# Second attention phase: layer-norm statistics of batches 2 to 7 shared between the scalar and vector engines in the opening step

A Trainium2 kernel in raw Bass, reviewed for correctness before it was run.

## The reference

~~~python
import numpy as np
import jax
import jax.numpy as jnp
def _softmax(x, axis=-1):
    return jax.nn.softmax(x, axis=axis)
def _gelu(x):
    return jax.nn.gelu(x, approximate=True)
def _silu(x):
    return jax.nn.silu(x)
def _sigmoid(x):
    return jax.nn.sigmoid(x)
def _layernorm(x, axis=-1, eps=1e-05):
    m = jnp.mean(x, axis=axis, keepdims=True)
    v = jnp.var(x, axis=axis, keepdims=True)
    return (x - m) / jnp.sqrt(v + eps)
def _scatter_add(tgt, idx, src, axis=0):
    return tgt.at[idx].add(src)
def _segment_sum(src, seg, n):
    return jax.ops.segment_sum(src, seg, n)
kernel_name = 'mk_adj_ffn_d2_adj_r2_04e87b'
def setup_inputs(seed: int=0):
    np.random.seed(seed)
    _w = jnp.asarray
    def _rec_inputs():
        import jax
        import jax.numpy as jnp
        _gk = jax.random.key(seed)
        x = -0.0005207 + 1.001 * jax.random.normal(jax.random.fold_in(_gk, 1), (8, 1024, 128), jnp.float32)
        _a = jax.random.bernoulli(jax.random.fold_in(_gk, 2), 0.0078125, (8, 1024, 1024))
        adj = _a.astype(jnp.int32)
        return (x, adj)
    x, adj = _rec_inputs()
    def _L0_gnn_setup():
        import jax, jax.numpy as jnp
        import numpy as np
        B, N, F = (4, 1024, 128)
        NEG = -9000000000000000.0
        key = jax.random.key(seed)
        k1, k2, k3, k4 = jax.random.split(key, 4)
        x = jax.random.normal(k1, (B, N, F), dtype=jnp.float32)
        adj = jax.random.randint(k2, (B, N, N), 0, 2, dtype=jnp.int32)
        W = jax.random.normal(k3, (F, F), dtype=jnp.float32) * 0.07
        a = jax.random.normal(k4, (2 * F, 1), dtype=jnp.float32) * 0.07
        return {'x': x, 'adj': adj, 'W': W, 'a': a}
    _L0_gnn_all = _L0_gnn_setup()
    _L0_gnn_in = {k: v for k, v in _L0_gnn_all.items() if k in ('W', 'a')}
    del _L0_gnn_all
    def _L0_ffn_setup():
        import jax, jax.numpy as jnp
        import numpy as np
        E = 8
        K = 2
        D = 128
        H = 256
        DOUT = 128
        EPS = 1e-05
        key = jax.random.key(seed)
        ks = jax.random.split(key, 9)
        s = 0.02
        return {'x': jax.random.normal(ks[0], (4, 4096, D), jnp.float32), 'gamma': 1.0 + 0.05 * jax.random.normal(ks[1], (D,), jnp.float32), 'beta': 0.05 * jax.random.normal(ks[2], (D,), jnp.float32), 'Wr': 0.01 * jax.random.normal(ks[3], (D, E), jnp.float32), 'br': jnp.zeros((E,), jnp.float32), 'W1': s * jax.random.normal(ks[4], (E, D, H), jnp.float32), 'b1': s * jax.random.normal(ks[5], (E, H), jnp.float32), 'W2': s * jax.random.normal(ks[6], (E, H, DOUT), jnp.float32), 'b2': s * jax.random.normal(ks[7], (E, DOUT), jnp.float32)}
    _L0_ffn_all = _L0_ffn_setup()
    _L0_ffn_in = {k: v for k, v in _L0_ffn_all.items() if k in ('gamma', 'beta', 'Wr', 'br', 'W1', 'b1', 'W2', 'b2')}
    del _L0_ffn_all
    def _L1_gnn_setup():
        import jax, jax.numpy as jnp
        import numpy as np
        B, N, D_IN, D_OUT, H = (8, 512, 128, 128, 8)
        HD = D_OUT // H
        ALPHA = 0.2
        key = jax.random.key(seed)
        k1, k2, k3, k4 = jax.random.split(key, 4)
        h = jax.random.normal(k1, (B, N, D_IN), dtype=jnp.float32)
        adj_mask = jax.random.randint(k2, (B, N, N), 0, 2, dtype=jnp.int64)
        idx = jnp.arange(N)
        adj_mask = adj_mask.at[:, idx, idx].set(1)
        lim_W = float(np.sqrt(6.0 / (D_IN + D_OUT)))
        W = jax.random.uniform(k3, (D_IN, D_OUT), minval=-lim_W, maxval=lim_W, dtype=jnp.float32)
        lim_a = float(np.sqrt(6.0 / (2 * HD + 1)))
        a = jax.random.uniform(k4, (2 * HD,), minval=-lim_a, maxval=lim_a, dtype=jnp.float32)
        return {'h': h, 'adj_mask': adj_mask, 'W': W, 'a': a}
    _L1_gnn_all = _L1_gnn_setup()
    _L1_gnn_in = {k: v for k, v in _L1_gnn_all.items() if k in ('W', 'a')}
    del _L1_gnn_all
    def _L1_ffn_setup():
        import jax, jax.numpy as jnp
        import numpy as np
        TOP_K = 2
        LN_EPS = 1e-05
        key = jax.random.key(seed)
        ks = jax.random.split(key, 8)
        B, S, D, E, H = (16, 512, 128, 8, 512)
        x = jax.random.normal(ks[0], (B, S, D), dtype=jnp.float32)
        Wr = jax.random.normal(ks[1], (D, E), dtype=jnp.float32) * 0.1
        br = jnp.zeros((E,), dtype=jnp.float32)
        ln_g = jnp.ones((E, D), dtype=jnp.float32)
        ln_b = jnp.zeros((E, D), dtype=jnp.float32)
        W1 = jax.random.normal(ks[2], (E, D, H), dtype=jnp.float32) * (1.0 / np.sqrt(D))
        b1 = jnp.zeros((E, H), dtype=jnp.float32)
        W2 = jax.random.normal(ks[3], (E, H, D), dtype=jnp.float32) * (1.0 / np.sqrt(H))
        b2 = jnp.zeros((E, D), dtype=jnp.float32)
        return {'x': x, 'Wr': Wr, 'br': br, 'ln_g': ln_g, 'ln_b': ln_b, 'W1': W1, 'b1': b1, 'W2': W2, 'b2': b2}
    _L1_ffn_all = _L1_ffn_setup()
    _L1_ffn_in = {k: v for k, v in _L1_ffn_all.items() if k in ('Wr', 'br', 'ln_g', 'ln_b', 'W1', 'b1', 'W2', 'b2')}
    del _L1_ffn_all
    return {'x': x, 'adj': adj, 'L0_gnn_W': _L0_gnn_in['W'], 'L0_gnn_a': _L0_gnn_in['a'], 'L0_ffn_gamma': _L0_ffn_in['gamma'], 'L0_ffn_beta': _L0_ffn_in['beta'], 'L0_ffn_Wr': _L0_ffn_in['Wr'], 'L0_ffn_br': _L0_ffn_in['br'], 'L0_ffn_W1': _L0_ffn_in['W1'], 'L0_ffn_b1': _L0_ffn_in['b1'], 'L0_ffn_W2': _L0_ffn_in['W2'], 'L0_ffn_b2': _L0_ffn_in['b2'], 'L1_gnn_W': _L1_gnn_in['W'], 'L1_gnn_a': _L1_gnn_in['a'], 'L1_ffn_Wr': _L1_ffn_in['Wr'], 'L1_ffn_br': _L1_ffn_in['br'], 'L1_ffn_ln_g': _L1_ffn_in['ln_g'], 'L1_ffn_ln_b': _L1_ffn_in['ln_b'], 'L1_ffn_W1': _L1_ffn_in['W1'], 'L1_ffn_b1': _L1_ffn_in['b1'], 'L1_ffn_W2': _L1_ffn_in['W2'], 'L1_ffn_b2': _L1_ffn_in['b2']}
def reference(x, adj, L0_gnn_W, L0_gnn_a, L0_ffn_gamma, L0_ffn_beta, L0_ffn_Wr, L0_ffn_br, L0_ffn_W1, L0_ffn_b1, L0_ffn_W2, L0_ffn_b2, L1_gnn_W, L1_gnn_a, L1_ffn_Wr, L1_ffn_br, L1_ffn_ln_g, L1_ffn_ln_b, L1_ffn_W1, L1_ffn_b1, L1_ffn_W2, L1_ffn_b2):
    import jax
    import jax.numpy as jnp
    def _L0_gnn_ref(x, adj, W, a):
        import jax, jax.numpy as jnp
        import numpy as np
        B, N, F = (4, 1024, 128)
        NEG = -9000000000000000.0
        h = jnp.einsum('bnf,fg->bng', x, W)
        f_src = h @ a[:F, 0]
        f_dst = h @ a[F:, 0]
        e = jax.nn.relu(f_src[:, :, None] + f_dst[:, None, :])
        att = jnp.where(adj > 0, e, NEG)
        att = jax.nn.softmax(att, axis=2)
        h_prime = jnp.einsum('bnm,bmf->bnf', att, h)
        return jax.nn.elu(h_prime)
    def _L0_ffn_ref(x, gamma, beta, Wr, br, W1, b1, W2, b2):
        import jax, jax.numpy as jnp
        import numpy as np
        E = 8
        K = 2
        D = 128
        H = 256
        DOUT = 128
        EPS = 1e-05
        mu = jnp.mean(x, axis=-1, keepdims=True)
        var = jnp.mean(jnp.square(x - mu), axis=-1, keepdims=True)
        xn = (x - mu) * jax.lax.rsqrt(var + EPS) * gamma + beta
        logits = jnp.einsum('bsd,de->bse', xn, Wr) + br
        top_vals, top_idx = jax.lax.top_k(logits, K)
        w = jax.nn.softmax(top_vals, axis=-1)
        w_full = jnp.einsum('bsk,bske->bse', w, jax.nn.one_hot(top_idx, E, dtype=w.dtype))
        y = jnp.zeros(x.shape[:-1] + (DOUT,), x.dtype)
        for e in range(E):
            h = jax.nn.gelu(jnp.einsum('bsd,dh->bsh', xn, W1[e]) + b1[e], approximate=False)
            y_e = jnp.einsum('bsh,hd->bsd', h, W2[e]) + b2[e]
            y = y + y_e * w_full[..., e, None]
        return y
    def _L1_gnn_ref(h, adj_mask, W, a):
        import jax, jax.numpy as jnp
        import numpy as np
        B, N, D_IN, D_OUT, H = (8, 512, 128, 128, 8)
        HD = D_OUT // H
        ALPHA = 0.2
        b, n, _ = h.shape
        Wh = (h @ W).reshape(b, n, H, HD).transpose(0, 2, 1, 3)
        a1, a2 = (a[:HD], a[HD:])
        e1 = jnp.einsum('bhnd,d->bhn', Wh, a1)
        e2 = jnp.einsum('bhnd,d->bhn', Wh, a2)
        e = e1[:, :, :, None] + e2[:, :, None, :]
        mask = adj_mask[:, None, :, :] == 0
        e = jnp.where(mask, -jnp.inf, e)
        e = jnp.where(e >= 0, e, ALPHA * e)
        attn = jax.nn.softmax(e, axis=-1)
        h_prime = jnp.einsum('bhij,bhjd->bhid', attn, Wh)
        return h_prime.transpose(0, 2, 1, 3).reshape(b, n, D_OUT)
    def _L1_ffn_ref(x, Wr, br, ln_g, ln_b, W1, b1, W2, b2):
        import jax, jax.numpy as jnp
        import numpy as np
        TOP_K = 2
        LN_EPS = 1e-05
        B, S, D = x.shape
        N = B * S
        xt = x.reshape(N, D)
        logits = xt @ Wr + br
        probs = jax.nn.softmax(logits, axis=-1)
        top_p, top_idx = jax.lax.top_k(probs, TOP_K)
        weights = top_p / top_p.sum(axis=-1, keepdims=True)
        mu = xt.mean(axis=-1, keepdims=True)
        var = ((xt - mu) ** 2).mean(axis=-1, keepdims=True)
        xn = (xt - mu) * jax.lax.rsqrt(var + LN_EPS)
        xe = xn[None, :, :] * ln_g[:, None, :] + ln_b[:, None, :]
        h = jax.nn.gelu(jnp.einsum('end,edh->enh', xe, W1) + b1[:, None, :], approximate=False)
        y = jnp.einsum('enh,ehd->end', h, W2) + b2[:, None, :]
        y_tok = jnp.transpose(y, (1, 0, 2))
        sel = jnp.take_along_axis(y_tok, top_idx[:, :, None], axis=1)
        out = (weights[:, :, None] * sel).sum(axis=1)
        return out.reshape(B, S, D)
    x = x + _L0_gnn_ref(_layernorm(x, axis=-1), adj, L0_gnn_W, L0_gnn_a)
    x = x + _L0_ffn_ref(_layernorm(x, axis=-1), L0_ffn_gamma, L0_ffn_beta, L0_ffn_Wr, L0_ffn_br, L0_ffn_W1, L0_ffn_b1, L0_ffn_W2, L0_ffn_b2)
    x = x + _L1_gnn_ref(_layernorm(x, axis=-1), adj, L1_gnn_W, L1_gnn_a)
    x = x + _L1_ffn_ref(_layernorm(x, axis=-1), L1_ffn_Wr, L1_ffn_br, L1_ffn_ln_g, L1_ffn_ln_b, L1_ffn_W1, L1_ffn_b1, L1_ffn_W2, L1_ffn_b2)
    return x
_drawn_inputs = setup_inputs
def setup_inputs(seed=0):
    import zlib
    import numpy as np
    out = dict(_drawn_inputs(seed))
    spreads = {'L0_ffn_br': (0.0, 0.1),
     'L1_ffn_br': (0.0, 0.1),
     'L1_ffn_ln_g': (1.0, 0.2),
     'L1_ffn_ln_b': (0.0, 0.1),
     'L1_ffn_b1': (0.0, 0.1),
     'L1_ffn_b2': (0.0, 0.1)}
    factors = {'L0_ffn_gamma': 4.993, 'L0_ffn_beta': 3.989, 'L0_ffn_b1': 3.936}
    for name, (base, spread) in spreads.items():
        noise = np.random.default_rng([zlib.crc32(name.encode()), seed]).standard_normal(out[name].shape)
        drawn = base * np.exp(spread * noise) if base else spread * noise
        out[name] = jnp.asarray(drawn.astype(out[name].dtype))
    for name, factor in factors.items():
        out[name] = (out[name] * factor).astype(out[name].dtype)
    return out
~~~

## The kernel before

This version passed the check below.

Parts that the change does not touch are left out, as marked.

~~~python
import concourse.bass as bass
from concourse import mybir
from contextlib import ExitStack
P = 128
B, N, D = 8, 1024, 128
NT = N // P
HALF = N // 2
EPS = 1e-5
FP32, FP32R, BF16 = mybir.dt.float32, mybir.dt.float32r, mybir.dt.bfloat16
FP8, I32, U32 = mybir.dt.float8e4, mybir.dt.int32, mybir.dt.uint32
ALU = mybir.AluOpType
ACT = mybir.ActivationFunctionType
AX = mybir.AxisListType
def wait(eng, s, v):
    if not isinstance(v, int) or v > 0:
        eng.wait_ge(s, v)
def hold(eng, *waits):
    for s, v in waits:
        wait(eng, s, v)
    eng.nop(nofuse=True)
RW = 144
TB = 256
TT = TB // P
NB = B * N * 2 // TB + 7
ES = B * N + TB
DUMMY = 8 * ES
ROWS = DUMMY + TB
SKIP = 1 << 20
E = 8
NR = 12
EXW = 256 // P + 2 + D
MOST = B * N // TB
# ... lines 33 to 35 left out
def router(nc, sb, sem, K, L, px, Wr, br, W1, b1, W2, b2, gamma, beta, RB, ex, padt, G, over, tb):
    last = L == 1
    H = W1.shape[2]
    HB = H // P
    EX = HB + 2 + D
    x_sb, ident, tab = K["x"], K["ident"], K["tab"]
    rows_d, pk_d = K["xs_dram"], K["pk_dram"][L]
    S = lambda n: sem(f"r{L}_{n}")
    T = lambda n, s, d: sb(f"r{L}_{n}", s, d)
# ... lines 45 to 349 left out
def phase_blocks(nc, sb, pb, sem, K, L, Wr, br, W1, b1, W2, b2, gamma, beta):
    H = W1.shape[2]
    HB = H // P
    EX = HB + 2 + D
    NM = NB * HB
    AHEAD, SKEW, GS, XB, WB, YB, TR = 3, 3, 6, 16, 8, 6, 4
# ... lines 356 to 358 left out
    S = lambda n: sem(f"f{L}_{n}")
    T = lambda n, s, d: sb(f"f{L}_{n}", s, d)
# ... lines 361 to 382 left out
    with nc.Block() as block:
        @block.sync
        def _(sp):
# ... lines 386 to 398 left out
            for b in range(B if last else 0):
                wait(sp, s_add, 2 * (b - 1))
                sp.dma_start(yb[:, b % 2, :, :, :], y_d[b * N:(b + 1) * N, :, :].rearrange("(t p) k d -> p t k d", p=P)).then_inc(s_yl[b % 2], 16)
                if b:
                    sp.wait_ge(s_add, 2 * b)
                    sp.dma_start(K["out"][:, (b - 1) * NT:b * NT, :], x_sb[:, (b - 1) * NT:b * NT, :]).then_inc(s_out, 16)
            if last:
                sp.wait_ge(s_add, 2 * B)
                sp.dma_start(K["out"][:, (B - 1) * NT:B * NT, :], x_sb[:, (B - 1) * NT:B * NT, :]).then_inc(s_out, 16)
                sp.wait_ge(s_out, 16 * B)
        @block.gpsimd
        def _(pool):
            for i in range(NB):
                pool.wait_ge(s_ysc, i + 1)
                for r in range(TT):
                    pool.indirect_dma_start(y_d.rearrange("n k d -> (n k) d"), bass.IndirectOffsetOnAxis(ap=Xb[:, i % XB, r, D:D + 1].bitcast(U32), axis=0),
                                            ys[:, i % YB, r, :], None, bounds_check=2 * B * N - 1, oob_is_err=False).then_inc(s_ys[i % YB], 16)
        @block.vector
        def _(dve):
# ... lines 418 to 442 left out
            for b in range(B if last else 0):
                dve.wait_ge(s_yl[b % 2], 16 * (b // 2 + 1))
                xb = x_sb[:, b * NT:(b + 1) * NT, :]
                dve.tensor_tensor(xb, xb, yb[:, b % 2, :, 0, :], ALU.add).then_inc(s_add, 1)
                dve.wait_ge(s_add, 2 * b + 1)
                dve.tensor_tensor(xb, xb, yb[:, b % 2, :, 1, :], ALU.add).then_inc(s_add, 1)
        @block.tensor
        def _(pe):
            def transpose_block(i):
                pe.wait_ge(s_X[i % XB], 16 * (i // XB + 1))
                wait(pe, s_XT, 2 * (i - 1))
                for r in range(TT):
                    ins = pe.transpose(xps[i % 2][:, r * P:(r + 1) * P], Xb[:, i % XB, r, 0:D], ident[:, :])
                ins.then_inc(s_xp, 1)
            def hidden(m):
                i, k = m // HB, m % HB
# ... lines 459 to 484 left out
        def _(act):
            def split_x(i):
                act.wait_ge(s_xp, i + 1)
                act.wait_ge(s_W[i % WB], 16 * (i // WB + 1))
                scale, bias = ex[:, i % WB, HB:HB + 1], ex[:, i % WB, HB + 1:HB + 2]
                wait(act, s_h, (i - TR + 1) * HB)
                act.activation(XTh[:, i % TR, :], xps[i % 2][:, :], ACT.Identity, scale=scale, bias=bias).then_inc(s_XT, 1)
                wait(act, s_XTl, i - 1)
                act.activation(XTf[:, i % 2, :], xps[i % 2][:, :], ACT.Identity, scale=scale, bias=bias).then_inc(s_XT, 1)
            def split_w(i):
                act.wait_ge(s_W[i % WB], 16 * (i // WB + 1))
                wait(act, s_h, (i - TR + 1) * HB)
                act.activation(w1h[:, i % TR, :], w1[:, i % WB, :], ACT.Copy).then_inc(s_wh, 1)
            for i in range(AHEAD):
                split_w(i)
                split_x(i)
            for m in range(NM):
                i, k = m // HB, m % HB
                act.wait_ge(s_h, m + 1)
                wait(act, s_y, m - GS + 1)
                act.activation(g[:, m % GS, :], hps[m % 4][:, :], ACT.Gelu, bias=ex[:, i % WB, k:k + 1]).then_inc(s_g, 1)
                if k == 0 and i + AHEAD < NB:
                    split_x(i + AHEAD)
                if k == HB // 2 and i + AHEAD < NB:
                    split_w(i + AHEAD)
def phase_gat0(nc, sb, pb, sem, K, x_dram, adj, W, a, layer, matrices):
# ... lines 511 to 517 left out
    V = sb("V", [P, 2, NT, D + 1], FP32)
# ... lines 519 to 529 left out
    F = sb("F", [P, 2, NT], FP32)
    Wext = sb("Wext", [P, D + 2], FP32)
    WT = sb("WT", [P, D], FP32)
# ... lines 533 to 546 left out
    HG = [(0, 3), (3, 3), (6, 2)]
    out = [pb(f"attout{i}", [P, 512], FP32) for i in range(3)]
    CE = D + 2
    scratch = raw[:, :, :].rearrange("p t j -> p (t j)").bitcast(FP32)
    R = router(nc, sb, sem, K, 0, sbc, *layer, RB=2,
               ex=att[:, :, :, :].rearrange("p s t d -> p (s t d)")[:, 0:E * EXW].rearrange("p (e w) -> p e w", w=EXW),
               padt=scratch[:, 0:TT * RW].rearrange("p (r w) -> p r w", w=RW),
               G=scratch[:, N:N + 2 * NB * (E - 1)].rearrange("p (k n e) -> p k n e", k=2, e=E - 1),
# ... lines 555 to 575 left out
    LAST, END = B - 1, B
# ... lines 577 to 579 left out
    with nc.Block() as block:
        @block.sync
        def _(sp):
            def load(c):
                for t in range(NT):
                    wait(sp, s_clip, (c - 1) * NT + t + 1)
                    sp.dma_start(raw[:, t, :], adj_v[bass.ds(c, 1), t, :, :].rearrange("o p j -> (o p) j")).then_inc(s_raw[t], 16)
            sp.dma_start(x_sb[:, 0:NT, :], x_v[:, 0:NT, :]).then_inc(s_x0, 16)
            sp.dma_start(Wext[:, 0:D], W).then_inc(s_w, 16)
            sp.dma_start(a2[:, 0:1], a[0:D, :]).then_inc(s_w, 16)
            sp.dma_start(a2[:, 1:2], a[D:2 * D, :]).then_inc(s_w, 16)
            load(0)
            sp.dma_start(x_sb[:, NT:B * NT, :], x_v[:, NT:B * NT, :]).then_inc(s_xr, 16)
            R.sp_setup(sp)
            def pack(L):
# ... lines 595 to 618 left out
        def _(pool):
# ... lines 620 to 623 left out
            def deviation(c):
                pool.wait_ge(s_var, c + 1)
                pool.tensor_tensor(rstd[:, :, :], mv[:, :, 1:2], powc[:, :, :], ALU.pow).then_inc(s_rstd, 1)
            def step(b, r, q, done, work, prepare):
                if b == -1:
# ... lines 629 to 662 left out
        def _(dve):
# ... lines 664 to 670 left out
            def weights(b, s, hf):
# ... lines 672 to 675 left out
                ins.then_inc(s_Pt[hf], 1)
            def moments(c):
                xt = lambda t: x_sb[:, bass.ds(c * NT + t, 1), :].rearrange("p o d -> p (o d)")
                for t in range(NT):
# ... lines 680 to 682 left out
                for t in range(NT):
                    ins = dve.bn_aggr(mv[:, t, :], stats[:, t, :])
                ins.then_inc(s_m, 1)
                dve.wait_ge(s_m, c + 1)
                dve.tensor_scalar(mv[:, :, 1:2], mv[:, :, 1:2], EPS, None, ALU.add).then_inc(s_var, 1)
            def normalise(c):
                xt = lambda t: x_sb[:, bass.ds(c * NT + t, 1), :].rearrange("p o d -> p (o d)")
                dve.wait_ge(s_rstd, c + 1)
                wait(dve, s_xp, c * 2)
                for t in range(NT):
                    ins = dve.tensor_scalar(xl[:, t, :], xt(t), mv[:, t, 0:1], rstd[:, t, :], ALU.subtract, ALU.mult)
                    if t % 4 == 3:
                        ins.then_inc(s_xl, 1)
            def clip_adj(c, hf):
                for t in range(4 * hf, 4 * hf + 4):
# ... lines 698 to 700 left out
            def largest(c):
                dve.wait_ge(s_V, c * 3 + 3)
                dve.reduce_max(dmax[:, 0:1], dcol[:, :], AX.X).then_inc(s_dm, 1)
                dve.wait_ge(s_dm, c + 1)
                dve.tensor_scalar(diag[:, :], ident[:, :], dmax[:, 0:1], None, ALU.mult).then_inc(s_dg, 1)
                wait(dve, s_hs, c)
                dve.reduce_sum(vsum[:, :], V[:, c % 2, :, 0:D].rearrange("p t d -> p d t"), AX.X).then_inc(s_vs, 1)
            def collect_largest(c):
                dve.wait_ge(s_mx, c + 1)
                dve.reduce_max(dmax[:, 1:2], misc[:, 2 * P:3 * P], AX.X).then_inc(s_dM, 1)
                dve.wait_ge(s_dM, c + 1)
                dve.tensor_scalar(ndmax[:, :], dmax[:, 1:2], -1.0, None, ALU.mult).then_inc(s_nd, 1)
            def finish(b, s, g):
                t0, n = HG[g]
                d = out[g][:, 0:n * (D + 1)].rearrange("p (t c) -> p t c", c=D + 1)[:, :, D]
                dve.wait_ge(s_out, b * NT + t0 + n)
                dve.tensor_scalar(lone[:, t0:t0 + n], d, 0.0, None, ALU.is_equal).then_inc(s_den, 1)
                dve.wait_ge(s_den, b * 6 + 2 * g + 1)
                dve.scalar_tensor_tensor(den[:, t0:t0 + n], lone[:, t0:t0 + n], float(N), d, ALU.mult, ALU.add).then_inc(s_den, 1)
# ... lines 720 to 723 left out
            def update(b, s):
# ... lines 725 to 730 left out
                dve.wait_ge(s_full, b + 1)
                dve.tensor_scalar(neg[:, :, :], att[:, s, :, :], 0.0, None, ALU.min).then_inc(s_neg, 1)
                xb = x_sb[:, bass.ds(b * NT, NT), :].rearrange("p t d -> p (t d)")
                dve.scalar_tensor_tensor(xb, att[:, s, :, :].rearrange("p t d -> p (t d)"), 0.0, xb, ALU.max, ALU.add).then_inc(s_up, 1)
# ... lines 735 to 806 left out
        def _(pe):
# ... lines 808 to 828 left out
            def project(c, f, part):
                if part < 2:
                    g = part
                    if g == 0:
                        wait(pe, s_hsum, c)
                        wait(pe, s_dM, c)
                    pe.wait_ge(s_xl, c * 2 + g + 1)
                    wait(pe, s_xT, c * 2 + g)
                    for t in range(4):
                        ins = pe.transpose(misc[:, t * P:(t + 1) * P], xl[:, g * 4 + t, :], ident[:, :])
                    ins.then_inc(s_xp, 1)
                elif part < 5:
                    g = part - 2
                    t0, n = HG[g]
                    pe.wait_ge(s_xT, c * 2 + 2)
                    wait(pe, s_V, c * 3 + g)
                    for t in range(n):
                        ins = pe.matmul(misc[:, t * CE:(t + 1) * CE], xT[:, (t0 + t) * P:(t0 + t + 1) * P], Wext[:, :], start=True, stop=True)
                    ins.then_inc(s_hp, 1)
                elif part == 5:
                    wait(pe, s_u, c * 3)
# ... lines 850 to 854 left out
                    for hf in range(2):
                        pe.matmul(sbc[hf][:, :], Wsrc[:, :], xT[:, hf * HALF:(hf + 1) * HALF], start=True, stop=True).then_inc(s_sbc, 1)
                else:
                    pe.wait_ge(s_vs, c + 1)
# ... lines 859 to 900 left out
        def _(act):
# ... lines 902 to 909 left out
            def evacuate_xT(c, g):
                act.wait_ge(s_xp, c * 2 + g + 1)
                wait(act, s_sbc, c * 2)
                act.activation(xT[:, g * 512:(g + 1) * 512], misc[:, :], ACT.Copy).then_inc(s_xT, 1)
            def values(c, f, g):
                t0, n = HG[g]
                act.wait_ge(s_hp, c * 3 + g + 1)
                hv = misc[:, 0:n * CE].rearrange("p (t c) -> p t c", c=CE)
                act.activation(V[:, f, t0:t0 + n, 0:D], hv[:, :, 0:D], ACT.Copy)
                act.activation(dcol[:, t0:t0 + n], hv[:, :, D + 1], ACT.Copy).then_inc(s_V, 1)
            def total(c, f):
                act.wait_ge(s_hs, c + 1)
                wait(act, s_full, c - 1)
                act.activation(hsum[:, f, :], misc[:, 0:D], ACT.Copy).then_inc(s_hsum, 1)
            def factors(c, f):
                act.wait_ge(s_dM, c + 1)
                wait(act, s_Pt[1], c - 1)
                for hf in range(2):
                    act.wait_ge(s_sbc, c * 2 + hf + 1)
                    act.activation(u[:, f, hf * HALF:(hf + 1) * HALF], sbc[hf][:, :], ACT.Relu, bias=dmax[:, 1:2]).then_inc(s_u, 1)
                act.wait_ge(s_u, c * 3 + 2)
                act.activation(u[:, f, :], u[:, f, :], ACT.Exp, scale=-1.0).then_inc(s_u, 1)
                act.wait_ge(s_nd, c + 1)
                act.wait_ge(s_u, c * 3 + 3)
                act.activation(F[:, f, :], dcol[:, :], ACT.Exp, bias=ndmax[:, :]).then_inc(s_F, 1)
            def scale(b, s, g):
                t0, n = HG[g]
# ... lines 937 to 941 left out
                for t in range(t0, t0 + n):
                    c0 = (t - t0) * (D + 1)
                    act.activation(att[:, s, t, :], out[g][:, c0:c0 + D], ACT.Copy, scale=rden[:, t:t + 1]).then_inc(s_att, 1)
            def negative(b):
                act.wait_ge(s_neg, b)
# ... lines 947 to 995 left out
                    if t == 6 and prepare:
                        total(b + 1, 1 - s)
            steps(step)
def phase_gat1(nc, sb, pb, sem, K, W, a, layer):
    NH, HD, ALPHA = 8, D // 8, 0.2
    C = HD + 1
    ONE = 0x38383838
    STEEP = 1e20
    BY_DVE = (2, 2, 2, 1) * (NH // 4)
    E2, E1R = slice(0, NH), slice(32, 32 + NH)
    x_sb, ident = K["x"], K["ident"]
    mask_dram = K["mask_dram"]
    S = lambda n: sem(f"g1_{n}")
    T = lambda n, s, d: sb(f"g1_{n}", s, d)
    mask = T("mask", [P, 2, NT, N], FP8)
    near = T("near", [P, 3, NT, N], FP8)
    s_row = T("s_row", [P, 3, N], FP32)
    e1T = T("e1T", [32 + NH, N], FP32)
    rows_dram = K["rows_dram"]
    xl = T("xl", [P, NT, D], FP32)
    xT = T("xT", [P, 2, N], FP32)
    stats = T("stats", [P, NT, 6], FP32)
    mv = T("mv", [P, B * NT, 2], FP32)
    rstd = T("rstd", [P, B * NT], FP32)
    powc = T("powc", [P, NT], FP32)
    y_d = K["y_dram"]
    yb = near[:, 1:3, :, :].rearrange("p s t n -> p (s t n)").bitcast(FP32).rearrange("p (s t k d) -> p s t k d", s=2, k=2, d=D)
    Wext = T("Wext", [P, D + 2 * NH], FP32)
    ab = T("ab", [P, 2 * HD], FP32)
    We = T("We", [P, 32 + NH], FP32)
    ones8 = T("ones8", [NH, P], FP32)
    largest2 = T("largest2", [NH, 1], FP32)
    diag2 = T("diag2", [NH, NH], FP32)
    hV = T("hV", [P, NT, D + 2 * NH], FP32)
    nd = T("nd", [P, 2, NT, NH], FP32)
    steep = T("steep", [P, 2, NT, NH], FP32)
    dmax = T("dmax", [P, NH], FP32)
    zz = T("zz", [P, 4, NT, NH], FP32)
    wtmp = zz[:, :, :, :].rearrange("p k t h -> p (k t h)").rearrange("p (k d) -> p k d", d=D)
    FF = T("FF", [P, 2, NT, NH], FP32)
    EE = T("EE", [P, 2, 2, NT, NH], FP32)
    g32 = T("g32", [P, NT, NH, 2 * C], FP32)
    G = T("G", [P, 2, NT, NH, 3, 2 * C], BF16)
    Af = T("Af", [P, 2, NT, NH, C], FP32)
    Bf = T("Bf", [P, 2, NT, NH, 2 * C], FP32)
    t1 = T("t1", [P, NT, NH, C], FP32)
    t2 = T("t2", [P, NT, NH, C], FP32)
    rden = T("rden", [P, NT, NH, 1], FP32)
    misc = pb("g1_misc", [P, 512], FP32)
    e1_ps = pb("g1_e1_ps", [P, 2, 512], FP32)
    ap = pb("g1_ap", [P, 512], FP32)
    bp = [pb(f"g1_bp{i}", [P, 2, 512], FP32) for i in range(2)]
    HG = [(0, 3), (3, 3), (6, 2)]
    CE = D + 2 * NH
    MX = e1_ps[:, 0, 0:NH]
    early = G[:, :, :, :, :, :].rearrange("p s t h k c -> p (s t h k c)").bitcast(FP32)
    late = Bf[:, :, :, :, :].rearrange("p s t h c -> p (s t h c)")
    EX = layer[2].shape[2] // P + 2 + D
    R = router(nc, sb, sem, K, 1, [e1_ps[:, 0, :], e1_ps[:, 1, :]], *layer, RB=2,
               ex=early[:, 0:E * EX].rearrange("p (e w) -> p e w", w=EX),
               padt=late[:, 0:TT * RW].rearrange("p (r w) -> p r w", w=RW),
               G=late[:, N:N + 2 * NB * (E - 1)].rearrange("p (k n e) -> p k n e", k=2, e=E - 1),
               over=late[:, 2 * N:2 * N + E * MOST].rearrange("p (e m) -> p e m", m=MOST),
               tb=late[:, 3 * N:3 * N + 5 * NB].rearrange("p (k n) -> p k n", n=NB))
    s_c, s_w, s_ws, s_mask = S("c"), S("w"), S("ws"), S("mask")
    s_add, s_st, s_m, s_var, s_rstd, s_xl, s_xp, s_xT, s_hp, s_hV = (S(n) for n in "add st m var rstd xl xp xT hp hV".split())
    s_yl = [S(f"yl{i}") for i in range(2)]
    s_lo, s_dg, s_mx, s_dM, s_nd, s_zf, s_zd, s_z, s_F, s_E, s_we = (S(n) for n in "lo dg mx dM nd zf zd z F E we".split())
    s_gv, s_g32, s_hi, s_rem, s_mid, s_G = (S(n) for n in "gv g32 hi rem mid G".split())
    s_row_ready = [S(f"row{i}") for i in range(3)]
    s_e1p, s_e1, s_e1st, s_cmp, s_cmpA, s_near, s_bp, s_Bf, s_ap, s_Af = (S(n) for n in "e1p e1 e1st cmp cmpA near bp Bf ap Af".split())
    s_prod, s_sum, s_rden, s_on, s_x = (S(n) for n in "prod sum rden on x".split())
    E1, LARGEST, BROADCAST, EVAC_E1 = 1, 4, 5, 7
    NORM, TRANSPOSE, EVAC_XT, PROJECT, EVAC_H, STEEPNESS, EXPONENTS, FACTORS, SCALED, HIGH, MIDDLE, REMAINDER, LOW = \
        4, (6, 8), (13, 15), (0, 2, 4), (3, 5, 7), 7, 8, 13, 10, 15, 17, 13, 15
    def combine(eng, b, s):
        eng.wait_ge(s_Bf, (b + 1) * 2 * NH)
        eng.wait_ge(s_Af, (b + 1) * NT)
        eng.wait_ge(s_E, (b + 1) * 2)
        wait(eng, s_x, b)
        eb = lambda k: EE[:, s, k, :, :].unsqueeze(3).to_broadcast([P, NT, NH, C])
        eng.tensor_tensor(t1[:, :, :, :], Bf[:, s, :, :, 0:C], eb(0), ALU.mult).then_inc(s_prod, 1)
        eng.tensor_tensor(t2[:, :, :, :], Af[:, s, :, :, :], Bf[:, s, :, :, C:2 * C], ALU.subtract).then_inc(s_prod, 1)
        eng.wait_ge(s_prod, b * 3 + 2)
        eng.tensor_tensor(t2[:, :, :, :], t2[:, :, :, :], eb(1), ALU.mult).then_inc(s_prod, 1)
        eng.wait_ge(s_prod, b * 3 + 3)
        eng.tensor_tensor(t1[:, :, :, :], t1[:, :, :, :], t2[:, :, :, :], ALU.add).then_inc(s_sum, 1)
# ... lines 1083 to 1093 left out
    LAST, END = B - 1, B
# ... lines 1095 to 1098 left out
    with nc.Block() as block:
        @block.sync
        def _(sp):
            def load_outputs(b):
                wait(sp, s_add, 2 * (b - 1))
                sp.dma_start(yb[:, b % 2, :, :, :], y_d[b * N:(b + 1) * N, :, :].rearrange("(t p) k d -> p t k d", p=P)).then_inc(s_yl[b % 2], 16)
            load_outputs(0)
# ... lines 1106 to 1144 left out
        def _(pool):
# ... lines 1146 to 1148 left out
            def deviation(c):
                pool.wait_ge(s_var, c + 1)
                pool.tensor_tensor(rstd[:, c * NT:(c + 1) * NT], mv[:, c * NT:(c + 1) * NT, 1], powc[:, :], ALU.pow).then_inc(s_rstd, 1)
            def step(b, r, q, done, work, prepare):
                s = b % 2
# ... lines 1154 to 1186 left out
        @block.vector
        def _(dve):
            dve.wait_ge(s_w, 32)
            for k in range(2):
                dve.tensor_tensor(wtmp[:, k, :].rearrange("p (h d) -> p h d", d=HD), Wext[:, 0:D].rearrange("p (h d) -> p h d", d=HD),
                                  ab[:, k * HD:(k + 1) * HD].unsqueeze(1).to_broadcast([P, NH, HD]), ALU.mult).then_inc(s_ws, 1)
            dve.wait_ge(s_ws, 2)
            for k in range(2):
                dve.reduce_sum(Wext[:, D + k * NH:D + (k + 1) * NH], wtmp[:, k, :].rearrange("p (h d) -> p h d", d=HD), AX.X).then_inc(s_ws, 1)
            dve.memset(We[:, :], 0.0).then_inc(s_we, 1)
            dve.wait_ge(s_ws, 4)
            dve.wait_ge(s_we, 1)
            dve.tensor_copy(We[:, E2], Wext[:, D + NH:CE]).then_inc(s_we, 1)
            dve.tensor_copy(We[:, E1R], Wext[:, D:D + NH]).then_inc(s_we, 1)
            def add_outputs(c):
                xb = x_sb[:, c * NT:(c + 1) * NT, :]
                dve.wait_ge(s_yl[c % 2], 16 * (c // 2 + 1))
                dve.tensor_tensor(xb, xb, yb[:, c % 2, :, 0, :], ALU.add).then_inc(s_add, 1)
                dve.wait_ge(s_add, 2 * c + 1)
                dve.tensor_tensor(xb, xb, yb[:, c % 2, :, 1, :], ALU.add).then_inc(s_add, 1)
                dve.wait_ge(s_add, 2 * c + 2)
                for t in range(NT):
                    ins = dve.bn_stats(stats[:, t, :], x_sb[:, c * NT + t, :])
                ins.then_inc(s_st, 1)
                dve.wait_ge(s_st, c + 1)
                for t in range(NT):
                    ins = dve.bn_aggr(mv[:, c * NT + t, :], stats[:, t, :])
                ins.then_inc(s_m, 1)
                dve.wait_ge(s_m, c + 1)
                dve.tensor_scalar(mv[:, c * NT:(c + 1) * NT, 1], mv[:, c * NT:(c + 1) * NT, 1], EPS, None, ALU.add).then_inc(s_var, 1)
            def normalise_at(c, n):
                xt = lambda t: x_sb[:, bass.ds(c * NT + t, 1), :].rearrange("p o d -> p (o d)")
                if n == NORM:
                    dve.wait_ge(s_rstd, c + 1)
                    wait(dve, s_xp, c * 2)
                    for t in range(NT):
                        ins = dve.tensor_scalar(xl[:, t, :], xt(t), mv[:, c * NT + t, 0:1], rstd[:, c * NT + t:c * NT + t + 1], ALU.subtract, ALU.mult)
                        if t % 4 == 3:
                            ins.then_inc(s_xl, 1)
            def prepare_at(c, f, n):
                e1, e2 = hV[:, :, D:D + NH], hV[:, :, D + NH:CE]
                if n in EVAC_H:
                    g = EVAC_H.index(n)
                    t0, k = HG[g]
                    dve.wait_ge(s_hp, c * 3 + g + 1)
                    dve.tensor_copy(hV[:, t0:t0 + k, :], misc[:, 0:k * CE].rearrange("p (t c) -> p t c", c=CE)).then_inc(s_hV, 1)
                if n == LARGEST:
                    dve.wait_ge(s_e1p, c * 2 + 2)
                    dve.reduce_max(largest2[:, :], e1_ps[E2, :, :].rearrange("p g n -> p (g n)"), AX.X).then_inc(s_lo, 1)
                    dve.wait_ge(s_lo, c + 1)
                    wait(dve, s_mx, c)
                    dve.tensor_scalar(diag2[:, :], ident[E2, E2], largest2[:, :], None, ALU.mult).then_inc(s_dg, 1)
                if n == STEEPNESS:
                    dve.wait_ge(s_mx, c + 1)
                    dve.tensor_copy(dmax[:, :], MX).then_inc(s_dM, 1)
                    dve.wait_ge(s_hV, c * 3 + 3)
                    dve.tensor_scalar(nd[:, f, :, :], e2, -1.0, None, ALU.mult).then_inc(s_nd, 1)
                    dve.tensor_scalar(steep[:, f, :, :], e2, STEEP, None, ALU.mult).then_inc(s_nd, 1)
                if n == EXPONENTS:
                    dve.wait_ge(s_dM, c + 1)
# ... lines 1247 to 1251 left out
                    dve.wait_ge(s_zd, c * 3 + 1)
                    dve.tensor_scalar(zz[:, 2, :, :], zz[:, 1, :, :], ALPHA, None, ALU.mult).then_inc(s_zd, 1)
                    dve.wait_ge(s_zd, c * 3 + 2)
                    dve.tensor_tensor(zz[:, 3, :, :], zz[:, 1, :, :], zz[:, 2, :, :], ALU.max).then_inc(s_zd, 1)
# ... lines 1256 to 1291 left out
            def sum_parts(b, s, h):
                k = b * NH + h
                dve.wait_ge(s_bp, k + 1)
                dve.reduce_sum(Bf[:, s, :, h, :].rearrange("p (g t) c -> p g t c", g=2),
                               bp[h % 2][:, :, 0:4 * 6 * C].rearrange("p g (t s c) -> p g t c s", s=3, c=2 * C), AX.X).then_inc(s_Bf, 2)
                dve.wait_ge(s_ap, k + 1)
                dve.tensor_copy(Af[:, s, h, :, :], ap[:, 0:NH * C].rearrange("p (h c) -> p h c", c=C)).then_inc(s_Af, 1)
            def step(b, r, q, done, work, prepare):
# ... lines 1300 to 1303 left out
                    normalise_at(0, NORM)
                if b == 0:
                    R.dve_setup(dve)
                if b == END:
                    sum_parts(b - 1, 1 - s, NH - 1)
                    combine(dve, b - 1, 1 - s)
                    R.dve_choose(dve, B - 2)
                    dve.wait_ge(s_sum, b)
                    dve.reciprocal(rden[:, :, :, :], t1[:, :, :, HD:C]).then_inc(s_rden, 1)
                    add(dve, b - 1)
                    dve.wait_ge(s_x, B)
                    R.dve_statistics(dve, B - 1)
                    R.dve_place(dve, B - 2)
                    R.dve_shift(dve, B - 1)
                    R.dve_choose(dve, B - 1)
                    R.dve_place(dve, B - 1)
                for h in range(NH if b < END else 0):
                    if work:
                        compare(b, s, h)
                    if b == -1 and h < B - 2:
                        add_outputs(h + 2)
                    if prepare:
                        prepare_at(b + 1, 1 - s, 2 * h)
                    if work:
                        keep_neighbours(b, s, h)
                        if h:
                            sum_parts(b, s, h - 1)
                    if h == 0 and done:
                        sum_parts(b - 1, 1 - s, NH - 1)
                    if h == 0 and 0 <= r < B:
                        dve.wait_ge(s_x, r + 1)
                        R.dve_statistics(dve, r)
                    if h == 1 and 0 <= r < B:
                        R.dve_shift(dve, r)
                    if h == 3 and q >= 0:
                        R.dve_place(dve, q)
                    if h == 3 and done:
                        dve.wait_ge(s_sum, b)
                        dve.reciprocal(rden[:, :, :, :], t1[:, :, :, HD:C]).then_inc(s_rden, 1)
                    if h == 7 and 0 <= r < B:
                        R.dve_choose(dve, r)
                    if b == LAST:
                        if h == 0:
# ... lines 1347 to 1366 left out
        def _(pe):
# ... lines 1368 to 1370 left out
            def transpose_at(c, n):
                if n in TRANSPOSE:
                    g = TRANSPOSE.index(n)
                    if g == 0:
                        wait(pe, s_hV, c * 3)
                    pe.wait_ge(s_xl, c * 2 + g + 1)
                    wait(pe, s_xT, c * 2 + g)
                    for t in range(4):
                        ins = pe.transpose(misc[:, t * P:(t + 1) * P], xl[:, g * 4 + t, :], ident[:, :])
                    ins.then_inc(s_xp, 1)
            def prepare_at(c, f, n):
                if n == E1:
# ... lines 1383 to 1385 left out
                    wait(pe, R.s_pf, c - 3)
                    pe.wait_ge(s_xT, c * 2 + 2)
                    for g in range(2):
                        pe.matmul(e1_ps[0:32 + NH, g, :], We[:, :], xT[:, f, g * 512:(g + 1) * 512], start=True, stop=True).then_inc(s_e1p, 1)
                if n == BROADCAST:
                    pe.wait_ge(s_e1, c + 1)
                    pe.wait_ge(s_dg, c + 1)
                    pe.matmul(MX, ones8[:, :], diag2[:, :], start=True, stop=True).then_inc(s_mx, 1)
                if n in PROJECT:
                    g = PROJECT.index(n)
                    t0, k = HG[g]
                    if g == 0:
                        pe.wait_ge(s_xT, c * 2 + 2)
                    wait(pe, s_hV, c * 3 + g)
                    for t in range(k):
                        ins = pe.matmul(misc[:, t * CE:(t + 1) * CE], xT[:, f, (t0 + t) * P:(t0 + t + 1) * P], Wext[:, :], start=True, stop=True)
                    ins.then_inc(s_hp, 1)
            def step(b, r, q, done, work, prepare):
                s = b % 2
# ... lines 1405 to 1453 left out
                            R.pe_transpose(pe, B - 2, 0)
                            R.pe_transpose(pe, B - 2, 1)
                if b == END:
                    R.pe_logits(pe, B - 2)
                    R.pe_prefix(pe, B - 2)
                    R.pe_transpose(pe, B - 1, 0)
                    R.pe_transpose(pe, B - 1, 1)
                    R.pe_logits(pe, B - 1)
                    R.pe_prefix(pe, B - 1)
            steps(step)
        @block.scalar
        def _(act):
            def compare(b, s, h):
                k = b * NH + h
                waits = [(s_row_ready[k % 3], (k // 3 + 1) * 16), (s_bp, k - 2), (s_add, 2 * B if k in (1, 2) else 0)]
                if h == 0:
                    waits.append((s_nd, b * 2 + 2))
                hold(act, *waits)
                for j in range(BY_DVE[h], NT):
                    ins = act.activation(near[:, k % 3, j, :], s_row[:, k % 3, :], ACT.Relu, scale=STEEP, bias=steep[:, s, j, h:h + 1], saturate=False)
                ins.then_inc(s_cmpA, 1)
            def evacuate_at(c, f, n):
                if n in EVAC_XT:
                    g = EVAC_XT.index(n)
                    act.wait_ge(s_xp, c * 2 + g + 1)
                    wait(act, s_e1p, (c - 1) * 2)
                    act.activation(xT[:, f, g * 512:(g + 1) * 512], misc[:, :], ACT.Copy).then_inc(s_xT, 1)
            def prepare_at(c, f, n):
                if n == EVAC_E1:
                    wait(act, s_e1st, c * 16)
                    act.wait_ge(s_e1p, c * 2 + 2)
                    act.activation(e1T[E1R, :], e1_ps[E1R, :, :].rearrange("p g n -> p (g n)"), ACT.Copy).then_inc(s_e1, 1)
                if n == FACTORS:
                    act.wait_ge(s_zf, c + 1)
                    wait(act, s_g32, c * 2)
                    wait(act, s_gv, c * 2)
                    act.activation(FF[:, 0, :, :], zz[:, 0, :, :], ACT.Exp, bias=K["lift"][:, :]).then_inc(s_F, 1)
                    act.activation(FF[:, 1, :, :], zz[:, 0, :, :], ACT.Exp, bias=K["lift"][:, :], scale=ALPHA).then_inc(s_F, 1)
                    act.wait_ge(s_z, c * 2 + 2)
                    wait(act, s_sum, c - 1)
                    for k in range(2):
                        act.activation(EE[:, f, k, :, :], zz[:, 1 + k, :, :], ACT.Exp).then_inc(s_E, 1)
                if n == HIGH:
                    act.wait_ge(s_g32, c * 2 + 2)
                    act.wait_ge(s_gv, c * 2 + 2)
                    wait(act, s_bp, (c - 1) * NH)
                    wait(act, s_ap, (c - 1) * NH)
                    if c == 0:
                        act.wait_ge(R.s_exd, 16)
                    act.activation(G[:, f, :, :, 0, :], g32[:, :, :, :], ACT.Copy).then_inc(s_hi, 1)
                if n == MIDDLE:
                    act.wait_ge(s_rem, c + 1)
                    act.activation(G[:, f, :, :, 1, :], g32[:, :, :, :], ACT.Copy).then_inc(s_mid, 1)
            def step(b, r, q, done, work, prepare):
                s = b % 2
                if b == -1:
                    for n in EVAC_XT:
                        evacuate_at(0, 0, n)
                if b == 1:
                    act.wait_ge(R.s_k, 2)
                for h in range(NH):
                    if work:
                        compare(b, s, h)
                    if h == 0 and b > 0 and work:
                        prepare_at(b, s, MIDDLE)
                    if prepare:
                        prepare_at(b + 1, 1 - s, 2 * h + 1)
                    if more(b):
                        evacuate_at(b + 2, s, 2 * h + 1)
                    if h == 1 and q >= 0:
                        R.act_prefix(act, q)
                    if h == 3 and 0 <= r < B:
                        R.act_normalise(act, r)
                    if h == 5 and 0 <= r < B:
                        R.act_evacuate(act, r, 0)
                        R.act_evacuate(act, r, 1)
                    if h == 6 and 0 <= r < B:
                        R.act_copy(act, r)
                    if h == 7 and 0 <= r < B:
                        R.act_logits(act, r)
                    if b == LAST:
                        if h == 3:
                            R.act_normalise(act, B - 3)
# ... lines 1537 to 1560 left out
def build(nc, A, out, stop=9):
    outer = ExitStack()
    with outer:
        sem = lambda n: outer.enter_context(nc.semaphore(n))
        keep = lambda n, s, d: outer.enter_context(nc.sbuf_tensor(n, s, d))
        K = dict(x=keep("x_sb", [P, B * NT, D], FP32), mask_dram=nc.dram_tensor("mask_dram", (B, P, NT, N // 4), I32, kind="Internal").ap(),
                 ident=keep("ident", [P, P], FP32), identb=keep("identb", [P, P], BF16), lift=keep("lift", [P, 1], FP32))
        K["rows_dram"] = nc.dram_tensor("rows_dram", (B, 8, N), FP32, kind="Internal").ap()
        K["xs_dram"] = nc.dram_tensor("xs_dram", (ROWS, RW), FP32, kind="Internal").ap()
        K["y_dram"] = nc.dram_tensor("y_dram", (B * N, 2, D), FP32, kind="Internal").ap()
        K["pk_dram"] = [nc.dram_tensor(f"pk{L}_dram", (E, P, 2 * H + H // P + 2 + D), FP32, kind="Internal").ap() for L, H in ((0, 256), (1, 512))]
# ... lines 1572 to 1586 left out
        def phase(f, *args):
            with ExitStack() as ctx:
                sb = lambda n, s, d: ctx.enter_context(nc.sbuf_tensor(n, s, d))
                pb = lambda n, s, d: ctx.enter_context(nc.psum_tensor(n, s, d))
                own = []
                def own_sem(n):
                    own.append(nc.alloc_semaphore(name=n))
# ... lines 1594 to 1602 left out
def kernel(**inputs):
# ... lines 1604 to 1609 left out
    for name in inputs:
        v = _np.ascontiguousarray(inputs[name])
        arrays[f"in_{name}"] = v
        args[name] = nc.dram_tensor(f"in_{name}", v.shape, _mybir.dt.from_np(v.dtype), kind="ExternalInput").ap()
    out = nc.dram_tensor("out_0", (8, 1024, 128), _mybir.dt.float32, kind="ExternalOutput").ap()
# ... lines 1615 to 1618 left out
~~~

## The change

In the opening step of `phase_gat1` the vector engine both adds the expert outputs to `x_sb` and computes layer-norm moments for all eight batches. This version moves most of the statistics for batches 2 to 7 to the scalar engine, which has little to do there. A `Copy` pass with `accum_out` gives row sums, and a `Square` pass biased by the negated mean gives centred sums of squares. The vector engine only scales these small results into `mv`. The unwanted elementwise outputs go to the `bp` PSUM tiles, which the attention matmuls do not need yet.

~~~diff
--- before.py
+++ after.py
@@ -1013,9 +1013,11 @@
     e1T = T("e1T", [32 + NH, N], FP32)
     rows_dram = K["rows_dram"]
     xl = T("xl", [P, NT, D], FP32)
     xT = T("xT", [P, 2, N], FP32)
+    BY_ACT = range(2, B)
     stats = T("stats", [P, NT, 6], FP32)
+    sums = T("sums", [P, 2, NT], FP32)
     mv = T("mv", [P, B * NT, 2], FP32)
     rstd = T("rstd", [P, B * NT], FP32)
     powc = T("powc", [P, NT], FP32)
     y_d = K["y_dram"]
@@ -1047,8 +1049,9 @@
     bp = [pb(f"g1_bp{i}", [P, 2, 512], FP32) for i in range(2)]
     HG = [(0, 3), (3, 3), (6, 2)]
     CE = D + 2 * NH
     MX = e1_ps[:, 0, 0:NH]
+    scraps = [p[:, :, :].rearrange("p g (t d) -> p (g t) d", d=D) for p in bp]
     early = G[:, :, :, :, :, :].rearrange("p s t h k c -> p (s t h k c)").bitcast(FP32)
     late = Bf[:, :, :, :, :].rearrange("p s t h c -> p (s t h c)")
     EX = layer[2].shape[2] // P + 2 + D
     R = router(nc, sb, sem, K, 1, [e1_ps[:, 0, :], e1_ps[:, 1, :]], *layer, RB=2,
@@ -1057,9 +1060,9 @@
                G=late[:, N:N + 2 * NB * (E - 1)].rearrange("p (k n e) -> p k n e", k=2, e=E - 1),
                over=late[:, 2 * N:2 * N + E * MOST].rearrange("p (e m) -> p e m", m=MOST),
                tb=late[:, 3 * N:3 * N + 5 * NB].rearrange("p (k n) -> p k n", n=NB))
     s_c, s_w, s_ws, s_mask = S("c"), S("w"), S("ws"), S("mask")
-    s_add, s_st, s_m, s_var, s_rstd, s_xl, s_xp, s_xT, s_hp, s_hV = (S(n) for n in "add st m var rstd xl xp xT hp hV".split())
+    s_add, s_s1, s_mean, s_s2, s_st, s_m, s_var, s_rstd, s_xl, s_xp, s_xT, s_hp, s_hV = (S(n) for n in "add s1 mean s2 st m var rstd xl xp xT hp hV".split())
     s_yl = [S(f"yl{i}") for i in range(2)]
     s_lo, s_dg, s_mx, s_dM, s_nd, s_zf, s_zd, s_z, s_F, s_E, s_we = (S(n) for n in "lo dg mx dM nd zf zd z F E we".split())
     s_gv, s_g32, s_hi, s_rem, s_mid, s_G = (S(n) for n in "gv g32 hi rem mid G".split())
     s_row_ready = [S(f"row{i}") for i in range(3)]
@@ -1204,8 +1207,10 @@
                 dve.tensor_tensor(xb, xb, yb[:, c % 2, :, 0, :], ALU.add).then_inc(s_add, 1)
                 dve.wait_ge(s_add, 2 * c + 1)
                 dve.tensor_tensor(xb, xb, yb[:, c % 2, :, 1, :], ALU.add).then_inc(s_add, 1)
                 dve.wait_ge(s_add, 2 * c + 2)
+                if c in BY_ACT:
+                    return
                 for t in range(NT):
                     ins = dve.bn_stats(stats[:, t, :], x_sb[:, c * NT + t, :])
                 ins.then_inc(s_st, 1)
                 dve.wait_ge(s_st, c + 1)
@@ -1213,8 +1218,17 @@
                     ins = dve.bn_aggr(mv[:, c * NT + t, :], stats[:, t, :])
                 ins.then_inc(s_m, 1)
                 dve.wait_ge(s_m, c + 1)
                 dve.tensor_scalar(mv[:, c * NT:(c + 1) * NT, 1], mv[:, c * NT:(c + 1) * NT, 1], EPS, None, ALU.add).then_inc(s_var, 1)
+            def mean(c):
+                k = c - BY_ACT[0]
+                dve.wait_ge(s_s1, k + 1)
+                dve.tensor_scalar(mv[:, c * NT:(c + 1) * NT, 0], sums[:, 0, :], 1.0 / D, None, ALU.mult).then_inc(s_m, 1)
+                dve.tensor_scalar(sums[:, 0, :], sums[:, 0, :], -1.0 / D, None, ALU.mult).then_inc(s_mean, 1)
+            def variance(c):
+                k = c - BY_ACT[0]
+                dve.wait_ge(s_s2, k + 1)
+                dve.tensor_scalar(mv[:, c * NT:(c + 1) * NT, 1], sums[:, 1, :], 1.0 / D, EPS, ALU.mult, ALU.add).then_inc(s_var, 1)
             def normalise_at(c, n):
                 xt = lambda t: x_sb[:, bass.ds(c * NT + t, 1), :].rearrange("p o d -> p (o d)")
                 if n == NORM:
                     dve.wait_ge(s_rstd, c + 1)
@@ -1321,8 +1335,14 @@
                     if work:
                         compare(b, s, h)
                     if b == -1 and h < B - 2:
                         add_outputs(h + 2)
+                    if b == -1 and 1 <= h < B - 1:
+                        if h > 1:
+                            variance(h)
+                        mean(h + 1)
+                    if b == -1 and h == B - 1:
+                        variance(h)
                     if prepare:
                         prepare_at(b + 1, 1 - s, 2 * h)
                     if work:
                         keep_neighbours(b, s, h)
@@ -1471,8 +1491,20 @@
                 hold(act, *waits)
                 for j in range(BY_DVE[h], NT):
                     ins = act.activation(near[:, k % 3, j, :], s_row[:, k % 3, :], ACT.Relu, scale=STEEP, bias=steep[:, s, j, h:h + 1], saturate=False)
                 ins.then_inc(s_cmpA, 1)
+            def moments(c):
+                k = c - BY_ACT[0]
+                xt = lambda t: x_sb[:, c * NT + t, :]
+                act.wait_ge(s_add, 2 * c + 2)
+                wait(act, s_var, c)
+                for t in range(NT):
+                    ins = act.activation(scraps[0][:, t, :], xt(t), ACT.Copy, accum_out=sums[:, 0, t:t + 1])
+                ins.then_inc(s_s1, 1)
+                act.wait_ge(s_mean, k + 1)
+                for t in range(NT):
+                    ins = act.activation(scraps[1][:, t, :], xt(t), ACT.Square, bias=sums[:, 0, t:t + 1], accum_out=sums[:, 1, t:t + 1])
+                ins.then_inc(s_s2, 1)
             def evacuate_at(c, f, n):
                 if n in EVAC_XT:
                     g = EVAC_XT.index(n)
                     act.wait_ge(s_xp, c * 2 + g + 1)
@@ -1511,8 +1543,10 @@
                         evacuate_at(0, 0, n)
                 if b == 1:
                     act.wait_ge(R.s_k, 2)
                 for h in range(NH):
+                    if b == -1 and h in BY_ACT:
+                        moments(h)
                     if work:
                         compare(b, s, h)
                     if h == 0 and b > 0 and work:
                         prepare_at(b, s, MIDDLE)
~~~

## The check

The check is the build for the chip, then a run in the instruction-level simulator with its race detector on. The run must end, and the outputs must be finite and agree with the reference within bounds. The ways it can end:

A. it passes
B. a data race: two accesses to the same memory (SBUF, PSUM or DRAM) that nothing orders, a PSUM bank conflict among them
C. a semaphore race: a wait that different increments can meet, or an increment or clear that is not ordered with a wait and can change what the wait sees
D. deadlock or hang: instructions wait on each other for ever, whether the build finds the cycle, the simulator stops, or the run times out
E. NaN or inf turns up in an output or on the way
F. wrong values: finite, but they differ from the reference by more than the check allows
G. a read of memory that was never written or still holds another tile's data, or an access out of bounds
H. the build refuses the kernel: no space, an operand or instruction that the hardware rules do not allow, or a check of the builder such as low-precision accumulation
I. the chip stops the program with an error

## The review, before the run

**Deadlock between ACT and DVE (highest risk).** In step -1, DVE runs these at trip h:
- h=0: add(2).
- h=1: add(3), mean(2).
- h=2 to 5: add(h+2), variance(h), mean(h+1).
- h=6: variance(6), mean(7).
- h=7: variance(7).

ACT runs `moments(h)` at the head of trips 2 to 7.
- `moments(2)` needs `s_add` ≥ 6 from DVE trip 0. It also needs `s_var` ≥ 2, from the two batches that keep `bn_stats`.
- `moments(c)` for c > 2 needs variance(c-1). DVE issues that just before the mean(c) that answers `moments(c)`, so the two engines alternate.
- mean(4) at DVE trip 3 needs ACT past `EVAC_E1` (n=7). That needs only `s_e1p` from a PE matmul at n=1.
- mean(7) at DVE trip 6 needs ACT past `FACTORS` and the first `EVAC_XT` of batch 1. These need EXPONENTS (DVE trip 4), the batch-1 normalise and PE transposes; none needs a later DVE trip.
- If SCALED (n=10) runs on DVE, it waits for `s_F` from ACT trip 6. `moments(6)` stands before that and needs only mean(6), which precedes SCALED in trip 5.

No cycle appears between these two engines or through PE. `load_outputs(7)` waits for `s_add` ≥ 12, reached at DVE trip 3.

**Pool.** `deviation(c)` waits for `s_var` ≥ c+1, and the last increment now arrives at DVE trip 7 instead of trip 5. The Pool step body is not shown.

Suppose Pool produced `s_gv` or `s_g32` for batch 0 only after deviation(7), and DVE ran REMAINDER (n=13, trip 6) waiting on `s_hi`. ACT's HIGH waits on both semaphores, so a cycle would close. If deviations are issued per step as b+2, nothing closes. This is the place that deserves the least trust.

**Counts.** `s_s1`, `s_mean` and `s_s2` each rise by one per batch, six in all, and k+1 runs from 1 to 6. `s_var` still totals 8 in batch order, all from DVE. `s_m` also stays on DVE, and its visible waits belong to batches 0 and 1.

**`sums`.** ACT writes row 0. DVE waits `s_s1`, copies the mean out and negates in place. ACT waits `s_mean` before using it as bias. Row 1 is read by `variance` after `s_s2`. The next `moments` overwrites neither row before `wait(act, s_var, c)`. In `mean`, the second instruction overwrites what the first reads. This is a write after a read on one engine, with no wait between the two.

**`mv`.** `normalise_at` reads the mean after `s_rstd`, which follows `s_var`, `s_s2` and `s_mean`. The first `mean` instruction lies earlier in the same queue.

**PSUM scratch.** `scraps` covers `bp[0]` and `bp[1]`, giving 8 slots of 128 fp32 each, with g stride 512 = 4×128. No visible step -1 work uses `bp`. PE's first attention matmul consumes `near`, whose ACT part follows the moments in program order and is signalled by `s_cmpA`. DVE's wait on `s_s2` orders it too. The Trainium skill's PSUM page says ACT writes leave `has_written` alone, so the later accumulation is unchanged.

**x_sb.** ACT reads after `s_add` ≥ 2c+2. The later residual write is ordered through `s_s2` and `s_var`.

**Numerics.** Σx/128, then Σ(x−mean)²/128 + EPS, all fp32, is the biased variance of the reference. The Trainium skill's ScalarE page gives `func(scale * in + bias)`, so the sign of the bias is right.

**Build.** `sums` costs 64 bytes per partition, though this phase aliases heavily, so a little space risk remains. The write dtype is fp32 and the bias is `[P, 1]`. `accum_out` on `Copy` is plausible but is not used in the visible code.

**Uninitialised reads.** Every `sums` slot is written before use, provided `accum_out` overwrites.

A 0.65, B 0.06, C 0.02, D 0.15, E 0.01, F 0.03, G 0.02, H 0.05, I 0.01

Forecast: A.

## The result

The version passed the check. It also gave the right result on a Trainium2 chip.

## An earlier try

An earlier version of this change failed with a data race:

~~~text
RaceCondition: Single-core race (core 0)
WRITE(g1_bp0) without proper synchronization with prior op WRITE(g1_bp0) which is Activation instruction #766, but this WRITE is only synchronized with Activation instructions through #764.
Prior Instruction I-21035 : ACT Activation wait:S[g1_var]>=2 out=[dt.float32@g1_bp0_set:[[1024, 128], [1, 128]], dt.float32@g1_sums_set:[[16, 128], [1, 1]]] in=[dt.float32@x_sb_set+2048:[[8192, 128], [1, 128]], 0, 1, 0] func=ActivationFunctionType.Copy 
Current Instruction I-21036 : ACT Activation out=[dt.float32@g1_bp0_set:[[1024, 128], [1, 128]], dt.float32@g1_sums_set+1:[[16, 128], [1, 1]]] in=[dt.float32@x_sb_set+2176:[[8192, 128], [1, 128]], 0, 1, 0] func=ActivationFunctionType.Copy 
~~~

From that version to this one:

~~~diff
--- before.py
+++ after.py
@@ -1044,19 +1044,19 @@
     t2 = T("t2", [P, NT, NH, C], FP32)
     rden = T("rden", [P, NT, NH, 1], FP32)
     misc = pb("g1_misc", [P, 512], FP32)
     e1_ps = pb("g1_e1_ps", [P, 2, 512], FP32)
     ap = pb("g1_ap", [P, 512], FP32)
     bp = [pb(f"g1_bp{i}", [P, 2, 512], FP32) for i in range(2)]
     HG = [(0, 3), (3, 3), (6, 2)]
     CE = D + 2 * NH
     MX = e1_ps[:, 0, 0:NH]
-    scrap = bp[0][:, 0, 0:D]
+    scraps = [p[:, :, :].rearrange("p g (t d) -> p (g t) d", d=D) for p in bp]
     early = G[:, :, :, :, :, :].rearrange("p s t h k c -> p (s t h k c)").bitcast(FP32)
     late = Bf[:, :, :, :, :].rearrange("p s t h c -> p (s t h c)")
     EX = layer[2].shape[2] // P + 2 + D
     R = router(nc, sb, sem, K, 1, [e1_ps[:, 0, :], e1_ps[:, 1, :]], *layer, RB=2,
                ex=early[:, 0:E * EX].rearrange("p (e w) -> p e w", w=EX),
                padt=late[:, 0:TT * RW].rearrange("p (r w) -> p r w", w=RW),
                G=late[:, N:N + 2 * NB * (E - 1)].rearrange("p (k n e) -> p k n e", k=2, e=E - 1),
                over=late[:, 2 * N:2 * N + E * MOST].rearrange("p (e m) -> p e m", m=MOST),
                tb=late[:, 3 * N:3 * N + 5 * NB].rearrange("p (k n) -> p k n", n=NB))
@@ -1492,23 +1492,23 @@
                 for j in range(BY_DVE[h], NT):
                     ins = act.activation(near[:, k % 3, j, :], s_row[:, k % 3, :], ACT.Relu, scale=STEEP, bias=steep[:, s, j, h:h + 1], saturate=False)
                 ins.then_inc(s_cmpA, 1)
             def moments(c):
                 k = c - BY_ACT[0]
                 xt = lambda t: x_sb[:, c * NT + t, :]
                 act.wait_ge(s_add, 2 * c + 2)
                 wait(act, s_var, c)
                 for t in range(NT):
-                    ins = act.activation(scrap, xt(t), ACT.Copy, accum_out=sums[:, 0, t:t + 1])
+                    ins = act.activation(scraps[0][:, t, :], xt(t), ACT.Copy, accum_out=sums[:, 0, t:t + 1])
                 ins.then_inc(s_s1, 1)
                 act.wait_ge(s_mean, k + 1)
                 for t in range(NT):
-                    ins = act.activation(scrap, xt(t), ACT.Square, bias=sums[:, 0, t:t + 1], accum_out=sums[:, 1, t:t + 1])
+                    ins = act.activation(scraps[1][:, t, :], xt(t), ACT.Square, bias=sums[:, 0, t:t + 1], accum_out=sums[:, 1, t:t + 1])
                 ins.then_inc(s_s2, 1)
             def evacuate_at(c, f, n):
                 if n in EVAC_XT:
                     g = EVAC_XT.index(n)
                     act.wait_ge(s_xp, c * 2 + g + 1)
                     wait(act, s_e1p, (c - 1) * 2)
                     act.activation(xT[:, f, g * 512:(g + 1) * 512], misc[:, :], ACT.Copy).then_inc(s_xT, 1)
             def prepare_at(c, f, n):
                 if n == EVAC_E1:
~~~

## Which parts matter

Each of these was run through the same check:

- the change without its part at lines 1475 to 1515 (from `def evacuate_at(c, f, n):`) of the kernel before: deadlocked ("DeadlockException: Deadlock detected! / simulate(): machine quiescent with 41 timeline(s) still parked — deadlock: /   core 0 I-11568: parked on SemWait { wait: SyncWait { sync_type: semaphore, id: 142, ant_name: Some("g1_add"), wait_mode: sem_ge_imm, wait_value: Some(10), wait_reg: None }, receive_overhead_ns: 0 }")

## Why

**Scratch writes on ACT.** This is the place the earlier try decides. There every statistics activation wrote one region, `scrap = bp[0][:, 0, 0:D]`. The race report names two neighbouring `Copy` instructions reading `x_sb_set+2048` and `x_sb_set+2176`. With 8·128 = 1024 elements per batch, these are tiles 0 and 1 of batch 2. Both write the same PSUM range, and the second is "only synchronized with Activation instructions through #764", short of #766. Issue order on one engine did not count as ordering for two writes to the same bytes, although nobody reads them.

This version gives each tile its own slot: `scraps[0][:, t, :]` for the `Copy` pass and `scraps[1][:, t, :]` for the `Square` pass. Each `bp` tile holds 2·512 = 8·128 fp32, exactly `NT` slots, so no two instructions of a pass share one.

**Reuse of a slot in the next batch.** The eight slots come round again in every batch. `moments(c)` runs `wait(act, s_var, c)` before its first activation. For c > 2 the c-th increment comes from `variance(c - 1)`, which waits on `s_s2` for batch c−1. That semaphore is raised on the last `Square` of the batch. ACT is therefore ordered behind its own earlier passes through DVE. The same chain keeps the next `Copy` pass from overwriting row 0 of `sums` while the last `Square` pass still uses it as bias.

**The handshake.** In a DVE trip `variance(h)` stands before `mean(h + 1)`. `moments(h + 1)` cannot start its `Copy` pass until `variance(h)` has raised `s_var` to h+1, and `mean(h + 1)` waits for that pass through `s_s1`. With the two calls swapped, DVE would wait on `s_s1` while ACT waited on `s_var`, and neither could go on (not run).

**The run with a part left out.** Without the ACT part at lines 1475 to 1515, which includes the call of `moments(h)`, the simulator deadlocked with a wait parked on `g1_add` ≥ 10. In DVE's order trip 0 adds batch 2, and trip 1 adds batch 3 and then runs `mean(2)`. Batch 4 is added only in trip 2. Two increments each for batches 0 to 3 make 8. DVE stands in `mean(2)`, waiting for an `s_s1` that no instruction raises. `load_outputs(6)` waits for 2·(6−1) = 10, which fits the parked wait. The printed line does not name the engine, so that match comes from counting.

**`sums` and `mv`.** The first instruction of `mean` reads row 0 and the second negates it in place. This is a write after a read on one engine with no wait between the two, and the detector did not report this pair. The `Square` pass reads the negated mean only after `act.wait_ge(s_mean, k + 1)`. `normalise_at` waits on `s_rstd`. Pool raises that after `s_var`, which for batches 2 to 7 follows `s_s2` and `s_mean`, so both columns of `mv` are finished.

**Numbers.** The mean is Σx/128 and the variance is Σ(x−mean)²/128 + `EPS`, in fp32. The `sums` slots serve six batches in turn, so an `accum_out` that added onto old contents would have spoiled the variances. The correct outputs show that it does not.

**Not settled.** No run isolates what orders PE's first matmul into `bp` after the last scratch write. None isolates Pool's handling of the later final `s_var` either. On both points the passing run shows only that the whole is ordered and ends. No run shows that the `Square` pass needs the second `bp` tile. The `s_s1` to `s_mean` chain would already order it behind the `Copy` pass.

## On a chip

A simulator pass by itself does not prove same-engine hand-offs on silicon. The Trainium skill's VectorE page reports that, without a semaphore, a ScalarE accumulator output used as the next op's scale operand is read stale; here, by the code, the sums pass through `s_s1` and `s_mean` before they serve as bias. This version also gave the right result on a Trainium2 chip, so the question is closed for that run.

## The review in hindsight

The forecast was right. The step that carried it was the trip-by-trip trace of DVE against ACT, with "DVE issues that just before the mean(c) that answers `moments(c)`, so the two engines alternate". The run with the ACT part left out agrees that DVE depends on ACT's pass; it does not test the order of the calls.

There is a real gap. Under PSUM scratch the review counted "8 slots of 128 fp32 each" but never said why eight are needed. It asked whether other engines touch `bp`, not whether ACT's own successive writes collide. Outside the deadlock trace it applied `wait(act, s_var, c)` only to `sums`, although the same wait orders the reuse of the scratch slots from batch to batch. A version with one shared scratch region could have passed that paragraph, and that is the earlier try which failed. The index `t` in `scraps[0][:, t, :]` and the repeated use over six batches were the lines to test.

Its largest doubt, Pool's order, was fairly marked as open. The 0.15 on deadlock covered both that order and the handshake; by the count above, the part-left-out run hung at the handshake.

## What to carry to other kernels

When an instruction is run only for its accumulator output, treat its discarded elementwise output as a real buffer: list every write to it and find what orders each pair, even on one engine. In the earlier try, two back-to-back activations into one throwaway PSUM region were a race; a slot per instruction, with a semaphore round trip before the slots come round again, cleared it. When work moves to a second engine with a per-batch exchange, write both engines' calls out in order and check that each wait's increment stands before anything that depends on that wait.
